# A change to a kernel

A Trainium2 kernel in raw Bass. Each change is traced through the code before it is run; then its result is given, and at the end why.

## The inputs

From the reference program:

~~~python
kernel_name = 'mk_early_fusion_d1_tok_img1024_r4_497c3c'
~~~

The reference program's inputs, by name, type and shape:

~~~text
x: float32 [64, 3, 224, 224]
txt: float32 [64, 32, 256]
L0_tok_W1: float32 [768, 256]
L0_tok_b1: float32 [256]
L0_tok_W2: float32 [256, 256]
L0_tok_b2: float32 [256]
L0_attn_ln1_w: float32 [256]
L0_attn_Wq: float32 [256, 256]
L0_attn_Wk: float32 [256, 256]
L0_attn_Wv: float32 [256, 256]
L0_attn_rel_bias: float32 [32, 16]
L0_attn_scale: float32 [16]
L0_attn_Wo: float32 [256, 256]
L0_attn_ln2_w: float32 [256]
L0_attn_W1: float32 [256, 1024]
L0_attn_W2: float32 [1024, 256]
L0_ffn_Wr: float32 [256, 8]
L0_ffn_W1: float32 [8, 256, 1024]
L0_ffn_b1: float32 [8, 1024]
L0_ffn_W2: float32 [8, 1024, 256]
L0_ffn_b2: float32 [8, 256]
~~~

## The kernel

This version passes the check below. Parts that the changes do not touch are left out, as marked.

~~~python
import concourse.bass as bass
from concourse import mybir
from contextlib import ExitStack
import numpy as np
def relative_bucket_runs(distances, buckets, max_distance):
    exact = buckets // 2
    n = np.arange(1, distances, dtype=np.int32)
    large = exact + (np.log(n.astype(np.float32) / np.float32(exact))
                     / np.float32(np.log(max_distance / exact)) * np.float32(buckets - exact)).astype(np.int32)
    bucket = np.where(n < exact, n, np.minimum(large, buckets - 1))
    runs = []
    for d, k in zip(n.tolist(), bucket.tolist()):
# ... lines 13 to 17 left out
class Chain:
    def __init__(self, eng, sem, wait_apart):
        self.wait_apart = wait_apart
        self.eng, self.sem, self.base, self.n, self.loops = eng, sem, 0, 0, []
# ... lines 22 to 29 left out
    def enter(self, trip, steps):
        self.loops.append((self.base, self.n, steps))
        self.base, self.n = trip * steps + (self.base + self.n), 0
    def leave(self, trips):
        base, n, steps = self.loops.pop()
        assert self.n == steps, (self.n, steps)
        self.base, self.n = base, n + trips * steps
def early_fusion_kernel(nc, x, txt, tok_W1, tok_b1, tok_W2, tok_b2, ln1_w, Wq, Wk, Wv, rel_bias, scale, Wo,
# ... lines 38 to 40 left out
    B, C, IMG, _ = x.shape
    TXT, D = txt.shape[1], txt.shape[2]
    PS = 16
    GP = IMG // PS
    NP_ = GP * GP
    S = NP_ + TXT
    T = S // 2
    LASTP = NP_ - T
    N = B * S
    PAIRS = B // 2
    NT = 4
    W = NT * T
    NTILES = N // T
    H = scale.shape[0]
    HD = D // H
    HV = HD + 1
    HP = 64
    NBUCK = rel_bias.shape[0]
    KC = D // 128
    HID = W1.shape[1]
    MC = HID // 128
    NE = Wr.shape[1]
    CAP = max(4, -(-2 * N // NE))
    GROUPS = CAP // W
    SLOTC = CAP // T
    R = 128 // NE
    GT = NTILES // R
    SEG = GT * T
    KROW = C * PS
    HALF = PS // 2
# ... lines 71 to 73 left out
    LT = NTILES // GROUPS
    SAFE = 75.0
    assert CAP == GROUPS * W and T <= 128 and LASTP > 0 and NTILES == R * GT and SLOTC == 32
    xd = nc.dram_tensor("xn_rows", (N, XW), F32)
# ... lines 78 to 81 left out
    with ctx:
        def sb(name, shape, dt=F32, stack=ctx):
            return stack.enter_context(nc.sbuf_tensor(name, shape, dt))
        def sem(name):
            return ctx.enter_context(nc.semaphore(name))
        logits = sb("logits", [T, NTILES, NE])
# ... lines 88 to 103 left out
        def s1(name, shape, dt=F32):
            return sb(name, shape, dt, p1)
        w1t = s1("w1t", [2 * KROW, HALF, D])
        w2t = s1("w2t", [128, KC, D])
        b1t = s1("b1t", [128, KC])
        b2t = s1("b2t", [T, D])
        wqkv = s1("wqkv", [128, KC, 3 * D])
        wo = s1("wo", [128, KC, D])
        w1m = s1("w1m", [128, KC, HID])
        w2m = s1("w2m", [128, MC, D])
        wr = s1("wr", [128, KC, NE])
# ... lines 115 to 123 left out
        img = [s1(f"img{b}", [2 * KROW, GP * IMG]) for b in range(2)]
        hid = s1("hid", [128, KC, 2 * NP_])
        h0 = s1("h0", [T, NT, D])
        xa = s1("xa", [T, NT, D])
        xs = s1("xs", [T, NT, D])
        xsT = s1("xsT", [128, KC, W])
# ... lines 130 to 134 left out
        qkT = s1("qkT", [128, H // 2, 2, W], F16)
        v1 = s1("v1", [T, NT, H, HV])
        p0 = [s1(f"p0_{k}", [T, 2, QW]) for k in range(2)]
        pm = [s1(f"pm_{k}", [T, 2, QW]) for k in range(2)]
        nwt = s1("nwt", [T, NT * 2 * H])
        ident_h = s1("ident_h", [T, T], F16)
# ... lines 141 to 147 stand in the diff
        xn2 = s1("xn2", [T, NT, D])
        st = s1("st", [T, NT, 6])
        mv1 = s1("mv1", [T, NT, 2])
        mv2 = s1("mv2", [T, NT, 2])
        lt = s1("lt", [T, 6, NT])
# ... lines 153 to 196 left out
        SC = [pb(f"SC{k}", [128, 2, 512]) for k in range(2)]
        Y = [pb(f"Y{k}", [128, 512]) for k in range(2)]
        weights_in, consts_in = sem("weights_in"), sem("consts_in")
        pool_consts = sem("pool_consts")
        zrow_ready, rows_out, toeplitz_in = sem("zrow_ready"), sem("rows_out"), sem("toeplitz_in")
        table_diff, table_exp, setup_done = sem("table_diff"), sem("table_exp"), sem("setup_done")
        img_in = [sem(f"img_in{b}") for b in range(2)]
        text_in = sem("text_in")
        filled = [sem(f"filled{k}") for k in range(2)]
        evacuated = [sem(f"evacuated{k}") for k in range(2)]
        ln1_stats, ln1_scales, xs_done = sem("ln1_stats"), sem("ln1_scales"), sem("xs_done")
# ... lines 208 to 213 stand in the diff
        dve_step, pool_step = sem("dve_step"), sem("pool_step")
        exps_done, score_ready, score_stored = sem("exps_done"), sem("score_ready"), sem("score_stored")
        shifted = sem("shifted")
        scoreT_filled, counts_ready, counts_summed = sem("scoreT_filled"), sem("counts_ready"), sem("counts_summed")
        offs_ready, offs_summed, pos_ready, posT_filled, pos_copied = (
            sem("offs_ready"), sem("offs_summed"), sem("pos_ready"), sem("posT_filled"), sem("pos_copied"))
        phase2_init = sem("phase2_init")
        onehot_ready, onehot_used, list_filled, list_done = (
            sem("onehot_ready"), sem("onehot_used"), sem("list_filled"), sem("list_done"))
        idx_ready = sem("idx_ready")
        gathered = [sem(f"gathered{k}") for k in range(2)]
        scattered = [sem(f"scattered{k}") for k in range(2)]
        expert_in = [sem(f"expert_in{k}") for k in range(2)]
        fb2_in = sem("fb2_in")
        filled2 = [sem(f"filled2_{k}") for k in range(4)]
# ... lines 229 to 264 stand in the diff
        X2T_AT, ROUTER_AT = 8, 10
        NG = H
        def pe_block(part, key, ins):
            ins.then_inc(filled[part.bank(*key)], 1)
        def pe_transposes(part, key, src):
            part.wait_free(pe, *key)
# ... lines 271 to 290 stand in the diff
                at = b * NP_ + half * T
                for m in range(KC):
                    last = pe.matmul(part.g("tok2", b)[0:n, half * D:(half + 1) * D], hid[:, m, at:at + n],
                                     w2t[:, m, :], start=m == 0, stop=m == KC - 1)
            pe_block(part, ("tok2", b), last)
# ... lines 296 to 316 left out
        def pe_qkT(part, j, c):
# ... lines 318 to 322 left out
            dst = part.g(*key)[:, 0:W].bitcast(F16)
# ... lines 324 to 329 left out
        def pe_scores(part, j, g, first):
# ... lines 331 to 335 left out
            for hh in range(2):
                lo = HP * hh
                rows = slice(lo, lo + HP)
                o = b * S
                dst = SC[g % 2]
# ... lines 341 to 363 left out
        def pe_w1(part, m):
            if m == 0:
                for c in range(KC):
                    part.wait_evacuated(pe, "y2T", c)
            part.wait_free(pe, "w1", m)
            for c in range(KC):
# ... lines 370 to 387 stand in the diff
                pe_scores(part, j, g, first)
                pe_qkT(part, j, g + 2)
            for g in range(NG):
                if g + 2 < NG:
# ... lines 392 to 401 stand in the diff
            for c in range(KC):
                pe_transposes(part, ("yT", c), lambda t: yn[:, t, c * 128:(c + 1) * 128])
        def pe_wo(part, j):
            for c in range(KC):
                part.wait_evacuated(pe, "yT", c)
            for b in range(2):
                part.wait_free(pe, "wo", b)
                for half in range(2):
                    t = 2 * b + half
                    for c in range(KC):
                        last = pe.matmul(part.g("wo", b)[0:T, half * D:(half + 1) * D], yT[:, c, t * T:(t + 1) * T],
                                         wo[:, c, :], start=c == 0, stop=c == KC - 1)
                pe_block(part, ("wo", b), last)
        def pe_y2T(part, j):
            for b in range(2):
# ... lines 417 to 437 stand in the diff
        NBLK = len(BLK)
        assert NBLK % 4 == 0
        def bank2(key):
# ... lines 441 to 443 left out
        def wait_evacuated2(eng, n, key):
            eng.wait_ge(evacuated2[bank2(key)], count2(n, key) + 1)
        def wait_free2(eng, n, key):
            eng.wait_ge(evacuated2[bank2(key)], n * (NBLK // 4) + ((2 + BLK[key]) // 4 + 1))
# ... lines 448 to 451 left out
        def _(sp):
            for half in range(2):
                for c in range(C):
                    src = tok_W1[c * PS * PS:(c + 1) * PS * PS, :].rearrange("(y x) d -> y x d", x=PS)
                    lo = half * KROW + c * PS
# ... lines 457 to 461 left out
            sp.dma_start(b2t[:, :], tok_b2.partition_broadcast(T)).then_inc(weights_in, 16)
            def load_images(j):
                for b in range(2):
                    for half in range(2):
                        for c in range(C):
                            lo = half * KROW + c * PS
                            src = x[2 * j + b] if isinstance(j, int) else x[bass.ds(2 * j + b, 1)].rearrange("o c y x -> (o c) y x")
                            src = src[c].rearrange("(g r) x -> r g x", r=PS)
                            n = IMG - half * HALF
# ... lines 471 to 481 stand in the diff
                sp.wait_ge(xn2_done, j + 2)
                dst = xd[bass.ds(j * W, W), 0:D] if not isinstance(j, int) else xd[j * W:(j + 1) * W, 0:D]
                sp.dma_start(dst.rearrange("(t p) d -> p t d", p=T), xn2[:, :, :]).then_inc(xn2_stored, 16)
            load_images(0)
            load_text(0)
            sp.wait_ge(zrow_ready, 1)
            pitch = 2 * S - 1 + T
            sp.dma_start(bass.AP(zrow_d, 0, [[T * pitch, H], [pitch + 1, T], [1, 2 * S - 1]]),
# ... lines 490 to 494 left out
            for k in range(2):
                h = k * (H // 2)
                m = mtmp[k][:, 0:H // 2 * QW].rearrange("p (h q) -> p h q", q=QW)
                sp.dma_start(bias_t[:, h:h + H // 2, 0:S], toep(h, S)).then_inc(toeplitz_in, 16)
                sp.dma_start(bias_t[:, h:h + H // 2, S:QW], toep(h, T)).then_inc(toeplitz_in, 16)
                sp.dma_start(m[:, :, 0:S], mx(h, 0, S)).then_inc(toeplitz_in, 16)
                sp.dma_start(m[:, :, S:QW], mx(h, T, T)).then_inc(toeplitz_in, 16)
# ... lines 502 to 523 stand in the diff
                sp.dma_start(we2[e][:, :, :], fW2[e].rearrange("(c p) n -> p c n", p=128)).then_inc(expert_in[e], 16)
            sp.dma_start(fb2b[:, :, :], fb2.partition_broadcast(T)).then_inc(fb2_in, 16)
            sp.wait_ge(score_ready, 1)
            sp.dma_start(xd[:, D:XW].rearrange("(t p) e -> p t e", p=T), score[:, :, :]).then_inc(score_stored, 16)
            for e in range(2, NE):
                n = (e - 2) * GROUPS + GROUPS - 1
                sp.wait_ge(filled2[bank2(("w2", 1))], count2(n, ("w2", 1)))
                sp.dma_start(we1[e % 2][:, :, :], fW1[e].rearrange("(c p) n -> p c n", p=128)).then_inc(expert_in[e % 2], 16)
                sp.dma_start(we2[e % 2][:, :, :], fW2[e].rearrange("(c p) n -> p c n", p=128)).then_inc(expert_in[e % 2], 16)
            sp.wait_ge(h1_stored, 16 * (PAIRS + 1))
            sp.wait_ge(xn2_stored, 16 * (PAIRS + 1))
            sp.wait_ge(score_stored, 16)
        @block.tensor
        def _(eng):
# ... lines 538 to 560 stand in the diff
                pe_w1(part, EARLY)
# ... lines 562 to 577 stand in the diff
                last = pe.transpose(SC[1][:, g // 4, (g % 4) * T:(g % 4 + 1) * T], by_group[:, g, :],
                                    ident[0:T, 0:T])
            last.then_inc(scoreT_filled, 1)
            with eng.Fori(0, 30) as k:
# ... lines 582 to 659 left out
        def act_evacuate(part, key, dst, cols=W):
            part.wait_filled(act, *key)
            act.copy(dst, part.g(*key)[0:dst.shape[0], 0:cols]).then_inc(evacuated[part.bank(*key)], 1)
        @block.scalar
        def _(eng):
            with nc.allow_non_contiguous_dma(reason="small vectors of weights"):
# ... lines 666 to 670 left out
                act.dma_start(b1t[:, :], tok_b1.rearrange("(c p) -> p c", p=128)).then_inc(consts_in, 16)
                for e in range(NE):
                    act.dma_start(fb1c[:, e, :], fb1[e].rearrange("(m p) -> p m", p=128)).then_inc(consts_in, 16)
            def qkT_evacuate(eng, part, c):
# ... lines 675 to 684 stand in the diff
            def queries_keys(part, j):
                if part.kind != "first":
                    act.wait_ge(qk_normed, j)
                for t in range(NT):
                    act_evacuate(part, ("qk", t), qkraw[:, t, :], 2 * D)
            def high_parts(j):
                for t in range(NT):
# ... lines 692 to 698 stand in the diff
                    if not (first and g < 2):
                        act.wait_ge(probs_done, NG * j + (g - 1))
# ... lines 701 to 708 stand in the diff
                    for half in range(2):
                        t = 2 * b + half
                        last = act.activation(junk[:, t, :], y2[:, t, :], ACT.Square, scale=D ** -0.5,
                                              accum_out=ss2[:, t:t + 1])
                last.then_inc(y2_sums, 1)
            def y2_transposed(part):
                for c in range(KC):
                    act_evacuate(part, ("y2T", c), yT[:, c, :])
            def relu(part, ms):
                for m in ms:
                    part.wait_filled(act, "w1", m)
                    act.activation(hT[:, m, :], part.g("w1", m)[:, 0:W], ACT.Relu).then_inc(evacuated[part.bank("w1", m)], 1)
# ... lines 721 to 744 stand in the diff
                xs_transposed(part)
                relu(part, [EARLY])
# ... lines 747 to 759 stand in the diff
            act.copy(xgT[:, 0, :], G2[0][:, 0:W]).then_inc(evacuated2[0], 1)
            with eng.Fori(0, NE) as e:
                with eng.Fori(0, GROUPS) as g:
                    n = e * GROUPS + g
                    for m in range(MC):
                        key = ("w1", m)
                        act.wait_ge(filled2[bank2(key)], count2(n, key))
                        bias = fb1c[:, :, :].rearrange("p e m -> p (e m)")[:, bass.ds(e * MC + m, 1)]
                        act.activation(hTe[:, m, :], G2[bank2(key)][:, 0:W], ACT.Gelu,
                                       bias=bias).then_inc(evacuated2[bank2(key)], 1)
# ... lines 770 to 774 left out
        def _(eng):
            chain = Chain(dve, dve_step, lambda: wait_apart(dve))
# ... lines 777 to 819 left out
            def evacuate(part, key, dst, cols=W):
                part.wait_filled(dve, *key)
                dve.tensor_copy(dst, part.g(*key)[0:dst.shape[0], 0:cols]).then_inc(evacuated[part.bank(*key)], 1)
            def stats(src, mv, done):
                for t in range(NT):
                    last = dve.bn_stats(st[:, t, :], src[:, t, :])
                step(last, apart=True)
                for t in range(NT):
                    last = dve.bn_aggr(mv[:, t, :], st[:, t, :])
# ... lines 829 to 835 stand in the diff
                    dve.tensor_tensor(h0[0:LASTP, 2 * b + 1, :], part.g("tok2", b)[0:LASTP, D:2 * D],
                                      b2t[0:LASTP, :], ALU.add).then_inc(evacuated[part.bank("tok2", b)], 1)
                for b in range(2):
                    part.wait_evacuated(dve, "tok2", b)
                dve.wait_ge(text_in, 16 * (j + 1))
                stats(h0, mv1, ln1_stats)
            def front_b(part, j):
                dve.wait_ge(ln1_scales, j + 1)
                for t in range(NT):
# ... lines 845 to 853 stand in the diff
                    step(dve.tensor_tensor(sqb[:, :], qkraw[:, t, :], qkraw[:, t, :], ALU.mult))
                    return dve.reduce_sum(ss[:, t, :], sqb[:, :].rearrange("p (h d) -> p h d", d=HD), AX.X)
                def values(b):
                    part.wait_filled(dve, "v", b)
                    src = part.g("v", b)[0:T, :].rearrange("p (t h d) -> p t h d", t=2, d=HD)
                    dve.tensor_copy(v1[:, 2 * b:2 * b + 2, :, 0:HD], src).then_inc(evacuated[part.bank("v", b)], 1)
# ... lines 860 to 890 left out
            def normalise_outputs(j, b):
# ... lines 892 to 896 left out
                for half in range(2):
                    y = Y[half][0:T, 0:H * HV].rearrange("p (h d) -> p h d", d=HV)
                    dst = yn[:, 2 * b + half, :].rearrange("p (h d) -> p h d", d=HD)
# ... lines 900 to 902 left out
            def relu(part, ms):
                for m in ms:
                    part.wait_filled(dve, "w1", m)
                    dve.tensor_scalar(hT[:, m, :], part.g("w1", m)[:, 0:W], 0.0, None,
                                      ALU.max).then_inc(evacuated[part.bank("w1", m)], 1)
            def mlp_out(part, j, b):
                dve.wait_ge(r2_done, j + 1)
                dve.wait_ge(hy_done, 2 * (j + 1))
                part.wait_filled(dve, "w2", b)
                for half in range(2):
                    t = 2 * b + half
                    last = dve.scalar_tensor_tensor(hy[:, t, :], part.g("w2", b)[0:T, half * D:(half + 1) * D],
# ... lines 915 to 922 stand in the diff
                dve.wait_ge(xn2_stored, 16 * (j + 1))
                for t in range(NT):
                    last = dve.tensor_scalar(xn2[:, t, :], hy[:, t, :], mv2[:, t, 0:1], rstd2[:, t:t + 1],
# ... lines 926 to 943 stand in the diff
                    dve.wait_ge(exp_done, NG * j + (g + 1))
                    if not (first and g < 2):
                        dve.wait_ge(pv_done, NG * j + (g - 1))
                    dve.tensor_tensor(pm[g % 2][:, :, :], p0[g % 2][:, :, :], bias_t[:, 2 * pair:2 * pair + 2, :],
                                      ALU.mult).then_inc(probs_done, 1)
                    if g % 2 == 0 and g + 3 < H // 2:
# ... lines 950 to 956 stand in the diff
                normalise_outputs(j, 1)
            part = Part("first", 0)
# ... lines 959 to 976 stand in the diff
            relu(part, range(4, MC))
            mlp_out(part, j, 0)
# ... lines 979 to 986 stand in the diff
            dve.wait_ge(phase2_init, 1)
            dve.tensor_tensor(score[:, :, :], logits[:, :, :], smax[:, :].unsqueeze(2).to_broadcast([T, NTILES, NE]),
                              ALU.subtract).then_inc(shifted, 1)
            dve.memset(bitv[:, :], float(1 << 29))
            dve.memset(thr[:, :], 0)
            dve.memset(slot_a[:, NE, :], 0.0)
            dve.memset(slot_b[:, NE, :], -1.0)
# ... lines 994 to 1036 left out
            for k in range(2):
                src = SC[1][0:T, k, :].rearrange("p (g r e) -> p g r e", g=GT // 2, e=NE)
                dst = posi[:, :, :].rearrange("p (r g) e -> p g r e", g=GT)[:, k * (GT // 2):(k + 1) * (GT // 2)]
# ... lines 1040 to 1047 left out
            def onehots(k, n, tile_at, wait=True):
# ... lines 1049 to 1052 left out
                ts = iota_b[:, bass.ds(tile_at, LT)].unsqueeze(2).to_broadcast([T, LT, SLOTC])
# ... lines 1054 to 1058 left out
            def close_list(e):
                dve.wait_ge(onehot_used, (e + 1) * GROUPS)
                step(dve.tensor_scalar(idx_t[:, :], Y[0][0:T, SLOTC:2 * SLOTC], float(T), None, ALU.mult))
                dst = idx_all[:, bass.ds(e * SLOTC, SLOTC)]
# ... lines 1063 to 1069 left out
            def group(e, half_n, k, q, last_of_expert):
# ... lines 1071 to 1077 left out
                for b in range(2):
                    key = ("w2", b)
                    dve.wait_ge(filled2[bank2(key)], count2(n, key))
                    bias = fb2b[:, :, :].rearrange("p e d -> p (e d)")[:, bass.ds(e * D, D)]
# ... lines 1082 to 1104 left out
        def _(eng):
            chain = Chain(pool, pool_step, lambda: wait_apart(pool))
# ... lines 1107 to 1125 left out
            def first_norm(j):
# ... lines 1127 to 1130 left out
                step(pool.tensor_tensor(lt[:, 2, :], lt[:, 2, :], mv1[:, :, 1], ALU.mult))
                step(pool.tensor_tensor(lt[:, 3, :], lt[:, 2, :], rms_eps[:, 0:NT], ALU.add))
                step(rsqrt(lt[:, 4, :], lt[:, 3, :], NT))
                pool.tensor_tensor(lt[:, 5, :], lt[:, 4, :], lt[:, 1, :], ALU.mult).then_inc(ln1_scales, 1)
            def residuals(part, j):
                pool.wait_ge(h1_stored, 16 * (j + 1))
                pool.wait_ge(xn2_done, j + 1)
# ... lines 1138 to 1144 stand in the diff
                rsqrt(r2[:, :], ss2[:, :], NT).then_inc(r2_done, 1)
            def second_norm(j):
                pool.wait_ge(ln2_stats, j + 1)
                step(pool.tensor_tensor(rstd2[:, :], mv2[:, :, 1], ln_eps[:, 0:NT], ALU.add))
                rsqrt(rstd2[:, :], rstd2[:, :], NT).then_inc(ln2_scales, 1)
            def high_parts_again(j):
                for t in range(NT):
                    scaled = NT * j + (t + 1)
                    if not isinstance(scaled, int):
                        scaled = pool.snap(pool.to_reg(scaled))
                        wait_apart(pool)
                    pool.wait_ge(qk_scaled, scaled)
                    for s, at in ((0, 2 * HD), (H, HD)):
                        src = qkraw[:, t, s * HD:(s + H) * HD].rearrange("p (h d) -> p h d", d=HD)
# ... lines 1159 to 1173 stand in the diff
            def gather(n, k):
                step(pool.tensor_copy(idx_cur[k][:, :], idx_all[:, bass.ds(n * NT, NT)]), apart=True)
                for t in range(NT):
                    pool.indirect_dma_start(
                        out=xg[k][:, t, :], out_offset=None, in_=xd[:, :],
                        in_offset=bass.IndirectOffsetOnAxis(ap=idx_cur[k][:, t:t + 1], axis=0)).then_inc(gathered[k], 16)
# ... lines 1180 to 1251 left out
~~~

## The check

Each version is built for the chip and then run in the instruction-level simulator with its race detector on. The run must end, and the outputs must be finite and agree with the reference within bounds. A version can fail by a data race, a semaphore race, a deadlock, NaN or inf, wrong values, a read of memory that it has not written, or a refusal by the build. The simulator fills memory that was never written with NaN and refuses most reads of bytes that still belong to an earlier tile. The race detector takes semaphore waits and drains, with what follows from them, as order. Queue order serves between TensorE's matmuls and transposes, except in the row-tile case below; on another engine it does not order a compute instruction's write after an earlier compute instruction's read, whatever the distance. It also counts as data races, when nothing orders them, two engines on one PSUM bank and 32-partition quadrant, reads included; two matmuls from different row tiles of one tiling mode into one bank and quadrant; and two Pool instructions in which different Q7 cores both read or both write the same 16 partitions, the cores being counted from each operand's start partition. A wait on an engine's compute instruction covers its earlier compute instructions. Most reads of SBUF or PSUM bytes last written under another tensor's name are refused, padding included.

## Change 1, to the kernel above

~~~diff
--- before.py
+++ after.py
@@ -141,7 +141,8 @@
         yrec = s1("yrec", [T, 2, H])
         yn = s1("yn", [T, NT, D])
         yT = s1("yT", [128, KC, W])
-        y2 = s1("y2", [T, NT, D])
+        y2 = yn
+        h0_copy = s1("h0_copy", [T, NT, D])
         hy = s1("hy", [T, NT, D])
         junk = s1("junk", [T, NT, D], BF16)
         hT = s1("hT", [128, MC, W])
@@ -208,6 +209,7 @@
         qk_scaled, qk_high, qk_copied, qk_normed = sem("qk_scaled"), sem("qk_high"), sem("qk_copied"), sem("qk_normed")
         scores_done, exp_done, probs_done, pv_done, y_normed = (
             sem("scores_done"), sem("exp_done"), sem("probs_done"), sem("pv_done"), sem("y_normed"))
+        h0_kept, xa_done = sem("h0_kept"), sem("xa_done")
         hy_done, y2_sums, r2_done = sem("hy_done"), sem("y2_sums"), sem("r2_done")
         ln2_stats, ln2_scales, xn2_done = sem("ln2_stats"), sem("ln2_scales"), sem("xn2_done")
         h1_stored, xn2_stored = sem("h1_stored"), sem("xn2_stored")
@@ -229,36 +231,53 @@
         evacuated2 = [sem(f"evacuated2_{k}") for k in range(4)]
         contrib_done = sem("contrib_done")
         QKV = [("qk", 0), ("qk", 1), ("v", 0), ("qk", 2), ("qk", 3), ("v", 1)]
-        QKT = [("qkT", c) for c in range(H // 2)]
-        ROUTER = [("x2T", 0), ("x2T", 1), ("rt", 0), ("rt", 1)]
-        EARLY = 4
+        BANKED = {
+            "front": ([("xsT", 1)], [("xsT", 0)]),
+            "qkv": ([("qk", 0), ("v", 0), ("qk", 3)], [("qk", 1), ("qk", 2), ("v", 1)]),
+            "qkT": ([("qkT", 1), ("qkT", 3)], [("qkT", 0), ("qkT", 2)] + [("qkT", c) for c in range(4, H // 2)]),
+            "after": ([("yT", 1), ("wo", 0), ("y2T", 0)], [("yT", 0), ("wo", 1), ("y2T", 1)]),
+            "router": [("x2T", 0), ("x2T", 1), ("rt", 0)],
+        }
+        EARLY = 3
+        w1_blocks = lambda k, lo, hi: [("w1", m) for m in range(lo, hi) if m % 2 == k]
+        body = (
+            [("tok2", 0)] + BANKED["after"][0] + w1_blocks(0, 0, EARLY) + BANKED["front"][0] + BANKED["qkv"][0]
+            + w1_blocks(0, EARLY, MC) + [("w2", 0)] + BANKED["qkT"][0] + [("w2", 1)] + BANKED["router"],
+            [("yT", 0), ("tok2", 1)] + BANKED["after"][1][1:] + w1_blocks(1, 0, EARLY) + BANKED["front"][1]
+            + w1_blocks(1, EARLY, EARLY + 1) + BANKED["qkv"][1] + w1_blocks(1, EARLY + 1, MC) + BANKED["qkT"][1],
+        )
         ORDER = {
-            "first": [("tok1", 0), ("tok1", 1), ("tok2", 0), ("tok2", 1), ("xsT", 0), ("xsT", 1)] + QKV + QKT,
-            "body": [("tok1", 0), ("yT", 0), ("yT", 1), ("tok1", 1), ("wo", 0), ("wo", 1), ("tok2", 0),
-                     ("y2T", 0), ("y2T", 1), ("tok2", 1)] + [("w1", m) for m in range(EARLY)]
-                    + [("xsT", 0), ("xsT", 1), ("w1", EARLY)] + QKV + [("w1", m) for m in range(EARLY + 1, MC)]
-                    + [("w2", 0), ("w2", 1)] + QKT + ROUTER,
-            "last": [("yT", 0), ("yT", 1), ("wo", 0), ("wo", 1), ("y2T", 0), ("y2T", 1)]
-                    + [("w1", m) for m in range(MC)] + [("w2", 0), ("w2", 1)] + ROUTER,
+            "first": ([("tok1", 0), ("tok2", 0)] + BANKED["front"][0] + BANKED["qkv"][0] + BANKED["qkT"][0] + [("next", 1)],
+                      [("tok1", 1), ("tok2", 1)] + BANKED["front"][1] + BANKED["qkv"][1] + BANKED["qkT"][1] + [("next", 0)]),
+            "body": (body[0] + [("next", 1)], body[1] + [("next", 0)]),
+            "final": body,
+            "last": (BANKED["after"][0] + w1_blocks(0, 0, MC) + [("w2", 0), ("w2", 1)] + BANKED["router"],
+                     BANKED["after"][1] + w1_blocks(1, 0, MC)),
         }
-        nf, nb = len(ORDER["first"]), len(ORDER["body"])
-        assert nf % 2 == 0 and nb % 2 == 0
         class Part:
             def __init__(self, kind, i):
                 self.kind, self.i, self.order = kind, i, ORDER[kind]
-                self.base = 0 if kind == "first" else nf // 2 + (i - 1) * (nb // 2)
+                count = lambda k: [len(blocks) for blocks in ORDER[k]]
+                if kind == "first":
+                    self.base = [0, 0]
+                elif kind == "last":
+                    self.base = [f + (PAIRS - 2) * b + e for f, b, e in zip(count("first"), count("body"), count("final"))]
+                else:
+                    self.base = [f + (i - 1) * b for f, b in zip(count("first"), count("body"))]
             def bank(self, *key):
-                return self.order.index(key) % 2
+                return 0 if key in self.order[0] else 1
             def count(self, *key):
-                return self.base + (self.order.index(key) // 2 + 1)
+                k = self.bank(*key)
+                return self.base[k] + (self.order[k].index(key) + 1)
             def wait_filled(self, eng, *key):
                 eng.wait_ge(filled[self.bank(*key)], self.count(*key))
             def wait_evacuated(self, eng, *key):
                 eng.wait_ge(evacuated[self.bank(*key)], self.count(*key))
             def wait_free(self, eng, *key):
-                n = self.order.index(key)
-                if self.kind != "first" or n >= 2:
-                    eng.wait_ge(evacuated[n % 2], self.base + n // 2)
+                k = self.bank(*key)
+                n = self.order[k].index(key)
+                if self.kind != "first" or n >= 1:
+                    eng.wait_ge(evacuated[k], self.base[k] + n)
             def g(self, *key):
                 return G[self.bank(*key)]
         pe = nc.tensor
@@ -271,20 +290,24 @@
             for t in range(NT):
                 last = pe.transpose(part.g(*key)[:, t * T:(t + 1) * T], src(t), ident[0:T, 0:T])
             pe_block(part, key, last)
-        def pe_tok1(part, j, m):
-            if m == 0:
-                for b in range(2):
-                    pe.wait_ge(img_in[b], 16 * 2 * C * (j + 1))
-            part.wait_free(pe, "tok1", m)
-            for b in range(2):
-                for q in range(HALF):
-                    last = pe.matmul(part.g("tok1", m)[:, b * NP_:(b + 1) * NP_], w1t[:, q, m * 128:(m + 1) * 128],
-                                     img[b][:, q:q + PS * (NP_ - 1) + 1:PS], start=q == 0, stop=q == HALF - 1)
-            pe_block(part, ("tok1", m), last)
+        def pe_tok1(part, key, steps):
+            m = key[1]
+            if steps[0] == 0:
+                part.wait_free(pe, *key)
+            for step_ in steps:
+                b, q = step_ // HALF, step_ % HALF
+                last = pe.matmul(part.g(*key)[:, b * NP_:(b + 1) * NP_], w1t[:, q, m * 128:(m + 1) * 128],
+                                 img[b][:, q:q + PS * (NP_ - 1) + 1:PS], start=q == 0, stop=q == HALF - 1)
+            if steps[-1] == 2 * HALF - 1:
+                pe_block(part, key, last)
         def pe_tok2(part, j, b):
             if b == 0:
-                for m in range(KC):
-                    part.wait_evacuated(pe, "tok1", m)
+                if part.kind == "first":
+                    for m in range(KC):
+                        part.wait_evacuated(pe, "tok1", m)
+                else:
+                    for k in range(2):
+                        pe.wait_ge(evacuated[k], part.base[k])
             part.wait_free(pe, "tok2", b)
             for half in range(2):
                 n = T if half == 0 else LASTP
@@ -370,18 +393,25 @@
                 last = pe.matmul(part.g("w1", m)[:, 0:W], w1m[:, c, m * 128:(m + 1) * 128], yT[:, c, :],
                                  start=c == 0, stop=c == KC - 1)
             pe_block(part, ("w1", m), last)
-        def pe_w2(part):
-            for m in range(MC - 2, MC):
-                part.wait_evacuated(pe, "w1", m)
-            for b in range(2):
+        def pe_w2(part, b, quarters=range(4)):
+            if b == 0:
+                for m in range(MC - 2, MC):
+                    part.wait_evacuated(pe, "w1", m)
+            if quarters[0] == 0:
                 part.wait_free(pe, "w2", b)
-                for half in range(2):
-                    t = 2 * b + half
-                    for m in range(MC):
-                        last = pe.matmul(part.g("w2", b)[0:T, half * D:(half + 1) * D], hT[:, m, t * T:(t + 1) * T],
-                                         w2m[:, m, :], start=m == 0, stop=m == MC - 1)
+            for q in quarters:
+                half = q // 2
+                t = 2 * b + half
+                for m in range(MC // 2 * (q % 2), MC // 2 * (q % 2 + 1)):
+                    last = pe.matmul(part.g("w2", b)[0:T, half * D:(half + 1) * D], hT[:, m, t * T:(t + 1) * T],
+                                     w2m[:, m, :], start=m == 0, stop=m == MC - 1)
+            if quarters[-1] == 3:
                 pe_block(part, ("w2", b), last)
-        def pe_attention(part, j, first):
+        NEXT_AT = {4 + n: (0, range(lo, hi)) for n, (lo, hi) in enumerate(
+            ((0, 3), (3, 6), (6, 9), (9, 12), (12, 14), (14, 16)))}
+        NEXT_AT.update({12 + n: (1, range(4 * n, 4 * n + 4)) for n in range(4)})
+        def pe_attention(part, j):
+            first = part.kind == "first"
             for g in range(2):
                 pe_qkT(part, j, g)
             for g in range(2):
@@ -392,10 +422,19 @@
                     pe_scores(part, j, g + 2, first)
                 if g + 4 < H // 2:
                     pe_qkT(part, j, g + 4)
-                if not first and g == X2T_AT:
-                    pe_x2T(part, j - 1)
-                if not first and g == ROUTER_AT:
-                    pe_router(part, j - 1)
+                if not first:
+                    if g < 4:
+                        pe_w2(part, 1, [g])
+                    if X2T_AT <= g < X2T_AT + KC:
+                        pe_x2T(part, j - 1, g - X2T_AT)
+                    if g == ROUTER_AT:
+                        pe_router(part, j - 1)
+                if part.kind != "final" and g in NEXT_AT:
+                    m, steps = NEXT_AT[g]
+                    if g == 4:
+                        for b in range(2):
+                            pe.wait_ge(img_in[b], 16 * 2 * C * (j + 2))
+                    pe_tok1(part, ("next", m), steps)
                 pe_pv(part, j, g, first)
         def pe_yT(part, j):
             pe.wait_ge(y_normed, 2 * (j + 1))
@@ -417,21 +456,18 @@
                 part.wait_evacuated(pe, "wo", b)
             for c in range(KC):
                 pe_transposes(part, ("y2T", c), lambda t: y2[:, t, c * 128:(c + 1) * 128])
-        def pe_x2T(part, j):
-            pe.wait_ge(xn2_done, j + 2)
-            for c in range(KC):
-                pe_transposes(part, ("x2T", c), lambda t: xn2[:, t, c * 128:(c + 1) * 128])
+        def pe_x2T(part, j, c):
+            if c == 0:
+                pe.wait_ge(xn2_done, j + 2)
+            pe_transposes(part, ("x2T", c), lambda t: xn2[:, t, c * 128:(c + 1) * 128])
         def pe_router(part, j):
-            for c in range(KC):
-                part.wait_evacuated(pe, "x2T", c)
-            for b in range(2):
-                part.wait_free(pe, "rt", b)
-                for half in range(2):
-                    t = 2 * b + half
-                    for c in range(KC):
-                        last = pe.matmul(part.g("rt", b)[0:T, half * NE:(half + 1) * NE], xsT[:, c, t * T:(t + 1) * T],
-                                         wr[:, c, :], start=c == 0, stop=c == KC - 1)
-                pe_block(part, ("rt", b), last)
+            part.wait_evacuated(pe, "x2T", KC - 1)
+            part.wait_free(pe, "rt", 0)
+            for t in range(NT):
+                for c in range(KC):
+                    last = pe.matmul(part.g("rt", 0)[0:T, t * NE:(t + 1) * NE], xsT[:, c, t * T:(t + 1) * T],
+                                     wr[:, c, :], start=c == 0, stop=c == KC - 1)
+            pe_block(part, ("rt", 0), last)
         G2 = [G[0], G[1], SC[0][:, 0, :], SC[0][:, 1, :]]
         BLK = {**{("w1", m): m for m in range(MC)}, ("xT", 0): MC, ("xT", 1): MC + 1, ("w2", 0): MC + 2,
                ("w2", 1): MC + 3}
@@ -471,11 +507,13 @@
                             dst = img[b][lo:lo + PS, :].rearrange("p (g x) -> p g x", x=IMG)
                             sp.dma_start(dst[:, :, 0:n], src[:, :, half * HALF:]).then_inc(img_in[b], 16)
             def load_text(j):
+                if not (isinstance(j, int) and j == 0):
+                    sp.wait_ge(h0_kept, j)
+                    sp.wait_ge(xa_done, j)
                 src = txt[2 * j:2 * j + 2] if isinstance(j, int) else txt[bass.ds(2 * j, 2)]
                 sp.dma_start(h0[LASTP:T, 1:NT:2, :], src.rearrange("b s d -> s b d")).then_inc(text_in, 16)
             def store_h1(part, j):
-                for b in range(2):
-                    part.wait_evacuated(sp, "w2", b)
+                part.wait_evacuated(sp, "w2", 1)
                 dst = out_rows[bass.ds(j * W, W)] if not isinstance(j, int) else out_rows[j * W:(j + 1) * W]
                 sp.dma_start(dst.rearrange("(t p) d -> p t d", p=T), hy[:, :, :]).then_inc(h1_stored, 16)
             def store_xn2(j):
@@ -502,22 +540,20 @@
             first = Part("first", 0)
             first.wait_filled(sp, "tok1", 1)
             load_images(1)
-            with sp.Fori(1, PAIRS - 1) as i:
+            load_text(1)
+            first.wait_filled(sp, "next", 1)
+            load_images(2)
+            with sp.Fori(1, PAIRS - 2) as i:
                 part = Part("body", i)
-                sp.wait_ge(hy_done, 2 * i)
-                load_text(i)
-                part.wait_filled(sp, "tok1", 1)
-                load_images(i + 1)
+                load_text(i + 1)
                 store_h1(part, i - 1)
                 store_xn2(i - 1)
-            i = PAIRS - 1
-            part = Part("body", i)
-            sp.wait_ge(hy_done, 2 * i)
-            load_text(i)
-            store_h1(part, i - 1)
-            store_xn2(i - 1)
-            store_h1(Part("last", PAIRS), PAIRS - 1)
-            store_xn2(PAIRS - 1)
+                part.wait_filled(sp, "next", 1)
+                load_images(i + 2)
+            load_text(PAIRS - 1)
+            for i, kind in ((PAIRS - 2, "body"), (PAIRS - 1, "final"), (PAIRS, "last")):
+                store_h1(Part(kind, i), i - 1)
+                store_xn2(i - 1)
             sp.wait_ge(phase2_init, 1)
             for e in range(2):
                 sp.dma_start(we1[e][:, :, :], fW1[e].rearrange("(c p) n -> p c n", p=128)).then_inc(expert_in[e], 16)
@@ -538,23 +574,22 @@
             pe.wait_ge(weights_in, 16 * 15)
             pe.wait_ge(pool_consts, 6)
             part = Part("first", 0)
+            for b in range(2):
+                pe.wait_ge(img_in[b], 16 * 2 * C)
             for m in range(KC):
-                pe_tok1(part, 0, m)
+                pe_tok1(part, ("tok1", m), range(2 * HALF))
             for b in range(2):
                 pe_tok2(part, 0, b)
             pe.wait_ge(setup_done, 1)
             pe_xsT(part, 0)
             pe_qkv(part, 0)
-            pe_attention(part, 0, True)
-            with eng.Fori(1, PAIRS) as i:
-                part = Part("body", i)
-                pe_tok1(part, i, 0)
+            pe_attention(part, 0)
+            def iteration(part, i):
+                pe_tok2(part, i, 0)
                 pe_yT(part, i - 1)
-                pe_tok1(part, i, 1)
+                pe_tok2(part, i, 1)
                 pe_wo(part, i - 1)
-                pe_tok2(part, i, 0)
                 pe_y2T(part, i - 1)
-                pe_tok2(part, i, 1)
                 for m in range(EARLY):
                     pe_w1(part, m)
                 pe_xsT(part, i)
@@ -562,16 +597,21 @@
                 pe_qkv(part, i)
                 for m in range(EARLY + 1, MC):
                     pe_w1(part, m)
-                pe_w2(part)
-                pe_attention(part, i, False)
+                pe_w2(part, 0)
+                pe_attention(part, i)
+            with eng.Fori(1, PAIRS - 1) as i:
+                iteration(Part("body", i), i)
+            iteration(Part("final", PAIRS - 1), PAIRS - 1)
             part = Part("last", PAIRS)
             pe_yT(part, PAIRS - 1)
             pe_wo(part, PAIRS - 1)
             pe_y2T(part, PAIRS - 1)
             for m in range(MC):
                 pe_w1(part, m)
-            pe_w2(part)
-            pe_x2T(part, PAIRS - 1)
+            for b in range(2):
+                pe_w2(part, b)
+            for c in range(KC):
+                pe_x2T(part, PAIRS - 1, c)
             pe_router(part, PAIRS - 1)
             pe.wait_ge(score_ready, 2)
             for g in range(GT):
@@ -675,10 +715,10 @@
                 part.wait_filled(eng, "qkT", c)
                 eng.copy(qkT[:, c, :, :].rearrange("p s w -> p (s w)"),
                          part.g("qkT", c)[:, 0:W].bitcast(F16)).then_inc(evacuated[part.bank("qkT", c)], 1)
-            def silu(part, m):
-                part.wait_filled(act, "tok1", m)
-                act.activation(hid[:, m, :], part.g("tok1", m)[:, 0:2 * NP_], ACT.Silu,
-                               bias=b1t[:, m:m + 1]).then_inc(evacuated[part.bank("tok1", m)], 1)
+            def silu(part, key):
+                part.wait_filled(act, *key)
+                act.activation(hid[:, key[1], :], part.g(*key)[:, 0:2 * NP_], ACT.Silu,
+                               bias=b1t[:, key[1]:key[1] + 1]).then_inc(evacuated[part.bank(*key)], 1)
             def xs_transposed(part):
                 for c in range(KC):
                     act_evacuate(part, ("xsT", c), xsT[:, c, :])
@@ -692,7 +732,8 @@
                     act.wait_ge(qk_scaled, NT * j + (t + 1))
                     src = qkraw[:, t, :].rearrange("p (h d) -> p h d", d=HD)
                     act.copy(qkp[:, t, :, 0:HD], src).then_inc(qk_high, 1)
-            def exps(part, j, first):
+            def exps(part, j):
+                first = part.kind == "first"
                 qkT_evacuate(act, part, 0)
                 for g in range(NG):
                     act.wait_ge(scores_done, NG * j + (g + 1))
@@ -701,8 +742,11 @@
                     act.activation(p0[g % 2][:, :, :], SC[g % 2][0:T, :, 0:QW], ACT.Exp).then_inc(exp_done, 1)
                     if g % 2 == 0 and g + 2 < H // 2:
                         qkT_evacuate(act, part, g + 2)
-                    if not first and g == X2T_AT + 2:
-                        x2_transposed(part)
+                    if not first and X2T_AT + 2 <= g < X2T_AT + 2 + KC:
+                        x2_transposed(part, g - X2T_AT - 2)
+                if part.kind != "final":
+                    for m in range(KC):
+                        silu(part, ("next", m))
             def squares(part):
                 for b in range(2):
                     part.wait_evacuated(act, "wo", b)
@@ -721,24 +765,20 @@
             def yT_evacuate(part):
                 for c in range(KC):
                     act_evacuate(part, ("yT", c), yT[:, c, :])
-            def x2_transposed(part):
-                for c in range(KC):
-                    act_evacuate(part, ("x2T", c), xsT[:, c, :])
+            def x2_transposed(part, c):
+                act_evacuate(part, ("x2T", c), xsT[:, c, :])
             act.wait_ge(consts_in, 16 * (6 + NE))
             act.wait_ge(table_diff, 1)
             act.activation(bias_t[:, :, :], bias_t[:, :, :], ACT.Exp).then_inc(table_exp, 1)
             part = Part("first", 0)
             for m in range(KC):
-                silu(part, m)
+                silu(part, ("tok1", m))
             xs_transposed(part)
             queries_keys(part, 0)
             high_parts(0)
-            exps(part, 0, True)
-            with eng.Fori(1, PAIRS) as i:
-                part = Part("body", i)
-                silu(part, 0)
+            exps(part, 0)
+            def iteration(part, i):
                 yT_evacuate(part)
-                silu(part, 1)
                 y2_transposed(part)
                 squares(part)
                 relu(part, range(EARLY))
@@ -747,13 +787,17 @@
                 queries_keys(part, i)
                 relu(part, range(EARLY + 1, MC))
                 high_parts(i)
-                exps(part, i, False)
+                exps(part, i)
+            with eng.Fori(1, PAIRS - 1) as i:
+                iteration(Part("body", i), i)
+            iteration(Part("final", PAIRS - 1), PAIRS - 1)
             part = Part("last", PAIRS)
             yT_evacuate(part)
             y2_transposed(part)
             squares(part)
             relu(part, range(4))
-            x2_transposed(part)
+            for c in range(KC):
+                x2_transposed(part, c)
             act.wait_ge(shifted, 1)
             act.activation(score[:, :, :], score[:, :, :], ACT.Exp).then_inc(exps_done, 1)
             act.wait_ge(filled2[0], 1)
@@ -829,7 +873,7 @@
                 last.then_inc(done, 1)
             def front_a(part, j, first):
                 if not first:
-                    dve.wait_ge(hy_done, 2 * j)
+                    dve.wait_ge(h0_kept, j)
                 for b in range(2):
                     part.wait_filled(dve, "tok2", b)
                     dve.tensor_tensor(h0[:, 2 * b, :], part.g("tok2", b)[0:T, 0:D], b2t[:, :], ALU.add)
@@ -845,9 +889,13 @@
                     last = dve.tensor_scalar(xs[:, t, :], h0[:, t, :], mv1[:, t, 0:1], lt[:, 5, t:t + 1],
                                              ALU.subtract, ALU.mult)
                 last.then_inc(xs_done, 1)
+                if part.kind != "first":
+                    for b in range(2):
+                        part.wait_evacuated(dve, "wo", b)
                 for t in range(NT):
-                    dve.tensor_scalar(xa[:, t, :], h0[:, t, :], mv1[:, t, 0:1], lt[:, 1, t:t + 1],
-                                      ALU.subtract, ALU.mult)
+                    last = dve.tensor_scalar(xa[:, t, :], h0[:, t, :], mv1[:, t, 0:1], lt[:, 1, t:t + 1],
+                                             ALU.subtract, ALU.mult)
+                last.then_inc(xa_done, 1)
             def qk_norm(part, j):
                 def sums(t):
                     part.wait_evacuated(dve, "qk", t)
@@ -915,8 +963,7 @@
                                                     r2[:, t:t + 1], hy[:, t, :], ALU.mult, ALU.add)
                 last.then_inc(evacuated[part.bank("w2", b)], 1)
                 if b == 1:
-                    for bb in range(2):
-                        part.wait_evacuated(dve, "w2", bb)
+                    part.wait_evacuated(dve, "w2", b)
                     stats(hy, mv2, ln2_stats)
             def second_norm(part, j):
                 dve.wait_ge(ln2_scales, j + 1)
@@ -926,18 +973,18 @@
                                              ALU.subtract, ALU.mult)
                 last.then_inc(xn2_done, 1)
             def router_out(part, j):
-                for b in range(2):
-                    part.wait_filled(dve, "rt", b)
-                    at = NT * j + 2 * b
-                    dst = logits[:, at:at + 2, :] if isinstance(j, int) else logits[:, bass.ds(at, 2), :]
-                    dve.tensor_copy(dst, part.g("rt", b)[0:T, 0:2 * NE].rearrange(
-                        "p (t e) -> p t e", e=NE)).then_inc(evacuated[part.bank("rt", b)], 1)
+                part.wait_filled(dve, "rt", 0)
+                at = NT * j
+                dst = logits[:, at:at + NT, :] if isinstance(j, int) else logits[:, bass.ds(at, NT), :]
+                dve.tensor_copy(dst, part.g("rt", 0)[0:T, 0:NT * NE].rearrange(
+                    "p (t e) -> p t e", e=NE)).then_inc(evacuated[part.bank("rt", 0)], 1)
             def tail(part, j):
                 for b in range(2):
                     part.wait_filled(dve, "wo", b)
                     dve.tensor_tensor(y2[:, 2 * b:2 * b + 2, :], part.g("wo", b)[0:T, :].rearrange("p (t d) -> p t d", d=D),
                                       xa[:, 2 * b:2 * b + 2, :], ALU.add).then_inc(evacuated[part.bank("wo", b)], 1)
-            def masked_probs(part, j, first):
+            def masked_probs(part, j):
+                first = part.kind == "first"
                 qkT_evacuate(part, 1)
                 for g in range(NG):
                     pair = g % (H // 2)
@@ -950,7 +997,9 @@
                         qkT_evacuate(part, g + 3)
                     if g == NG // 2:
                         normalise_outputs(j, 0)
-                    if not first and g == X2T_AT - 3:
+                    if not first and g == 5:
+                        mlp_out(part, j - 1, 1)
+                    if not first and g == X2T_AT - 1:
                         second_norm(part, j - 1)
                     if not first and g == ROUTER_AT + 2:
                         router_out(part, j - 1)
@@ -959,18 +1008,19 @@
             front_a(part, 0, True)
             front_b(part, 0)
             qk_norm(part, 0)
-            masked_probs(part, 0, True)
-            with eng.Fori(1, PAIRS) as i:
-                chain.enter(i - 1, 25)
-                part = Part("body", i)
+            masked_probs(part, 0)
+            def iteration(part, i):
+                front_a(part, i, False)
                 tail(part, i - 1)
-                front_a(part, i, False)
                 front_b(part, i)
                 qk_norm(part, i)
-                for b in range(2):
-                    mlp_out(part, i - 1, b)
-                masked_probs(part, i, False)
-            chain.leave(PAIRS - 1)
+                mlp_out(part, i - 1, 0)
+                masked_probs(part, i)
+            with eng.Fori(1, PAIRS - 1) as i:
+                chain.enter(i - 1, 25)
+                iteration(Part("body", i), i)
+            chain.leave(PAIRS - 2)
+            iteration(Part("final", PAIRS - 1), PAIRS - 1)
             j = PAIRS - 1
             part = Part("last", PAIRS)
             tail(part, j)
@@ -979,8 +1029,7 @@
             mlp_out(part, j, 1)
             second_norm(part, j)
             router_out(part, j)
-            for b in range(2):
-                part.wait_evacuated(dve, "rt", b)
+            part.wait_evacuated(dve, "rt", 0)
             dve.wait_ge(h1_stored, 16 * (PAIRS + 1))
             dve.wait_ge(xn2_stored, 16 * (PAIRS + 1))
             dve.reduce_max(smax[:, :], logits[:, :, :], AX.X).then_inc(phase2_init, 1)
@@ -1138,7 +1187,9 @@
                 for b in range(2):
                     part.wait_evacuated(pool, "wo", b)
                     ts = slice(2 * b, 2 * b + 2)
-                    pool.tensor_tensor(hy[:, ts, :], y2[:, ts, :], h0[:, ts, :], ALU.add).then_inc(hy_done, 1)
+                    pool.tensor_tensor(hy[:, ts, :], y2[:, ts, :], h0_copy[:, ts, :], ALU.add).then_inc(hy_done, 1)
+            def keep_h0(j):
+                pool.tensor_copy(h0_copy[:, :, :], h0[:, :, :]).then_inc(h0_kept, 1)
             def second_rms(j):
                 pool.wait_ge(y2_sums, j + 1)
                 step(pool.tensor_tensor(ss2[:, :], ss2[:, :], rms_eps[:, 0:NT], ALU.add))
@@ -1159,15 +1210,20 @@
                         last = pool.tensor_copy(qkp[:, t, s:s + H, at:at + HD], src)
                 last.then_inc(qk_copied, 1)
             first_norm(0)
+            keep_h0(0)
             high_parts_again(0)
-            with eng.Fori(1, PAIRS) as i:
-                chain.enter(i - 1, 8)
-                residuals(Part("body", i), i - 1)
+            def iteration(part, i):
                 first_norm(i)
+                residuals(part, i - 1)
                 second_rms(i - 1)
+                keep_h0(i)
                 high_parts_again(i)
                 second_norm(i - 1)
-            chain.leave(PAIRS - 1)
+            with eng.Fori(1, PAIRS - 1) as i:
+                chain.enter(i - 1, 8)
+                iteration(Part("body", i), i)
+            chain.leave(PAIRS - 2)
+            iteration(Part("final", PAIRS - 1), PAIRS - 1)
             residuals(Part("last", PAIRS), PAIRS - 1)
             second_rms(PAIRS - 1)
             second_norm(PAIRS - 1)
~~~

### Trace

1. The hunks, in order.
- `y2 = yn` alias; new `h0_copy`.
- New semaphores `h0_kept`, `xa_done`.
- `ORDER` becomes one list per bank `G[0]`/`G[1]`; kinds first/body/final/last; `EARLY = 3`; per-bank `base`.
- `pe_tok1` split into steps; `pe_tok2` waits on `base`.
- `pe_w2` in quarters; `NEXT_AT`; `w2 1`, `x2T`, router and `next` placed inside the attention loop.
- `pe_x2T` per chunk; router in one block `rt 0`.
- SP: `load_text` waits on `h0_kept`/`xa_done`; `store_h1` waits on `w2 1`; new loop.
- PE and ACT: `iteration`, peeled final; `silu` of `next` after `exps`.
- DVE: `front_a` before `tail`; `wo` wait before `xa`; `mlp_out 1` at g=5; `second_norm` at g=7.
- Pool: `keep_h0`, reordered iteration.

2. Sizes. `NEXT_AT` reaches g=15, so H=16 and eight `qkT` chunks. The `xT` keys suggest KC=2, and `NBLK % 4 == 0` fits MC=8. SBUF loses `y2` and gains an equal `h0_copy`.

3. Does PE issue order match each bank list in the body?
- Bank 0: tok2 0, yT1, wo0, y2T0, w1 0, w1 2, xsT1, qk0, v0, qk3, w1 4, w1 6, w2 0, qkT1, qkT3, w2 1, x2T0, x2T1, rt0, next1.
- Bank 1: yT0, tok2 1, wo1, y2T1, w1 1, xsT0, w1 3, qk1, qk2, v1, w1 5, w1 7, qkT0, 2, 4, 5, 6, 7, next0.
- `iteration` issues tok2 0, yT0, yT1, tok2 1, wo, y2T, w1 0–2, xsT, w1 3, QKV, w1 4–7, w2 0. Attention issues qkT0–3, then qkT4–7 and `w2 1` at g=0–3, next0 at g=4–9, x2T at 8 and 9, rt at 10, next1 at 12–15. Both lists agree.
- The bodies of `pe_xsT` and `pe_qkv` are left out.
- First has 9 and 13 blocks, body 20 and 19, final 19 and 18. For i=1 `base` is [9, 13], the totals after `next`. The last `base` adds PAIRS−2 bodies and one final, as the loops run.
- `wait_free` makes fill and evacuation alternate per bank, so each count has one producer.

4. Deadlock in attention, with qkT4–7 sharing bank 1?
- qkT4 (PE g=0) needs qkT2 evacuated, by ACT after exp 0.
- qkT5 (g=1) needs qkT4 evacuated, by ACT after exp 2; scores 2 went out at g=0.
- qkT6 (g=2) needs DVE after probs 2, which needs `pv_done` +1, from g=0.
- qkT7 (g=3) needs ACT after exp 4, which needs scores 4 (g=2) and `probs_done` +3.
- next0 (g=4) needs DVE after probs 4, with `pv_done` +3 from pv 2.
- The hidden waits of `pe_scores` and `pe_pv` are not traced. Every printed wait is met by earlier PE work.

5. Deadlock on bank 0?
- qkT1 needs `mlp_out 0`, which needs `r2_done` and `hy_done`; Pool gives both before `keep_h0`.
- `w2 1` needs qkT3 evacuated, at DVE g=0.
- x2T0 (g=8) needs `xn2_done` from DVE g=7; probs 7 needs `pv_done` +6.
- x2T1 (g=9) needs ACT after exp 10: scores 10 at g=8, `probs_done` +9.
- The router (g=10) needs ACT after exp 11: scores 11 at g=9.
- next1 (g=12) needs `router_out` after probs 12, which needs pv 10, issued at g=10.
No cycle forms.

6. Split accumulation groups. The Trainium skill, "PSUM — Partial Sum Buffer", says a starting matmul clears the written-bits of its whole bank on the quadrants it writes. While `w2 1` is open, bank 0 takes no other block. While next0 is open, bank 1 takes none. Inside `next`, b=1 starts after b=0 has stopped, and the router's four groups also run in sequence. The sums survive.

7. The alias `y2 = yn`. `tail` writes after `wait_filled(dve, "wo", b)`, which covers PE's earlier yT reads. The next write is `normalise_outputs(j, 0)` at g=8. Its three earlier readers are ordered in `mlp_out 0`:
- ACT squares through `y2_sums` and `r2_done`.
- Pool through `hy_done`.
- PE y2T through the filled `w2`.
It is one tensor object, so no foreign name is read.

8. `h0_copy` on Pool. `keep_h0(0)` writes it before `residuals(0)`, with the `step` calls of `first_norm(1)` between. `keep_h0(i)` overwrites it after `residuals(i-1)` has read it. Queue order does not count here. The `step(pool.tensor_tensor(ss2…))` in `second_rms` lies between, and a wait on it covers earlier Pool work; the body of `step` is left out. The last `residuals` follows the `step` of `second_norm`. The values are pair i−1's `h0`, as needed. Operands are SBUF and start at partition 0.

9. `h0`. `front_a(i)` waits `h0_kept ≥ i`; DVE's own `xa` reads are covered by the steps in `qk_norm`. `load_text(j)` waits `h0_kept` and `xa_done` at j. Load j+1 follows `keep_h0(j)`, hence the `text_in` wait for j, so one text DMA is in flight at a time. That `first_norm` waits `ln1_stats` stands in omitted lines.

10. `xa`, `st`, `mv1`, `r2`.
- `tail` now reads `xa` just before `front_b` writes it; the added `wait_evacuated(dve, "wo", b)` orders them.
- `bn_stats` into `st` follows a wait on DVE's own `tok2` or `w2 1` increment.
- Pool's reads of `mv1` lie behind `h0_kept`.
- `r2` is rewritten after `y2_sums`, which follows `tail` and so the previous `mlp_out 1`.

11. SP and images. Loads 0, 1, 2, then i+2 up to PAIRS−1 give PAIRS loads. The body at j=PAIRS−2 waits `16*2*C*PAIRS`, which matches. Load 1 follows the filled `tok1 1` and each later load the filled `next 1`, covering all `img` reads. `load_text(i+1)` needs `keep_h0(i)`, thus `residuals(i-1)` and the store of i−2, issued a trip earlier. After the loop the same holds for `load_text(PAIRS-1)`. `store_h1` waits `w2 1`, which covers `mlp_out 0` on DVE.

12. `hid` and `xsT`. `silu(next)` writes `hid` after a fill that follows this trip's `tok2` reads. The next `pe_tok2` waits both banks at `base`. The router's wait on x2T1 covers x2T0, both being ACT copies.

13. Chains and the last part. The `stats` step moved but stays within the trip, so DVE keeps 25; `keep_h0` has no step, so Pool keeps 8. `leave(PAIRS - 2)` equals the trips of `Fori(1, PAIRS - 1)`. In last, `w1 6` and `w1 7` end their banks' chains, so `pe_w2` sees all of `hT`. `w2 1` waits for `w2 0` through `wait_free`.

14. No fault was found on the printed lines. The riskiest new accesses are the Pool overwrite of `h0_copy`, closed by the `step` in `second_rms`, and the `yn` overwrite, closed by `dve.wait_ge(r2_done, j + 1)` and the `hy_done` wait. The version is expected to pass.

Verdict before the run: it passes the check (chance of passing: 80 in 100).

### Result

The version passed the check.

## Why change 1 passed

A near version failed with a data race:

~~~text
RaceCondition: Single-core race (core 0)
WRITE(xa) without proper synchronization with prior op READ(xa) which is DVE instruction #162, but this WRITE is only synchronized with DVE instructions through #161.
Prior Instruction I-3366 : DVE TensorTensor wait:S[filled0]>=R[DVE_tmp_3363] out=[dt.float32@yn_set:[[1024, 114], [1, 512]]] in=[dt.float32@G0_set:[[512, 114], [1, 512]], dt.float32@xa_set:[[1024, 114], [1, 512]]] op=AluOpType.add  update:S[evacuated0]++1
[cut]
~~~

From that version to this one:

~~~diff
--- before.py
+++ after.py
@@ -890,4 +890,7 @@
                                              ALU.subtract, ALU.mult)
                 last.then_inc(xs_done, 1)
+                if part.kind != "first":
+                    for b in range(2):
+                        part.wait_evacuated(dve, "wo", b)
                 for t in range(NT):
                     last = dve.tensor_scalar(xa[:, t, :], h0[:, t, :], mv1[:, t, 0:1], lt[:, 1, t:t + 1],
~~~

The weak spot is `xa` on VectorE. The change orders the trip as `front_a`, `tail`, `front_b`. `tail` reads pair i−1's `xa`, and `front_b` then overwrites it.

The deciding rule is the check's: outside TensorE, queue order does not order a compute instruction's write after an earlier compute instruction's read. In the earlier kernel `front_a` stood between the two, and its `dve.wait_ge(hy_done, 2 * j)` covered `tail` through Pool's `wait_evacuated(pool, "wo", b)`. Now the only earlier wait in `front_b` is `ln1_scales`, which likely derives from `ln1_stats`, raised before `tail`.

The near version's message fits. The prior read I-3366 writes `yn_set` (the alias `y2 = yn`), reads `G0_set` and `xa_set`, and raises `evacuated0`. That is `tail` at b=0, since `("wo", 0)` lies in bank 0. The write was ordered only through #161, likely the last `bn_aggr`, one short of #162. The write is likely the first `dve.tensor_scalar(xa[:, t, :], …)`.

The added `part.wait_evacuated(dve, "wo", b)` for both b waits on `tail`'s own increments, one per bank, so both reads finish before the write. Kind "first" has no `tail` and skips it. Whether the chip would corrupt `xa` without the wait: not run.

The trace in hindsight. Step 10 decided it: it saw `tail` reading `xa` just before `front_b` writes it and named the closing wait. Step 14 left `xa` out of its riskiest accesses. The block counts 9/13, 20/19 and 19/18 recount correctly for H=16, KC=2, MC=8. Step 2 inferred those sizes; MC=8 was a guess, while the message's 512 columns for two tiles give D=256, hence KC=2. Steps 3, 4, 8, 9 and 13 rested on left-out lines (`pe_xsT`, `pe_qkv`, `pe_scores`, `pe_pv`, `step`, the waits of `first_norm`). The pass settles those doubts for the simulator only.

To carry over. When a change reorders blocks on one engine other than TensorE, list each buffer that one block reads and a later block overwrites. Check that a wait covering the read still stands between them, since a moved block takes its waits along.
